# A change to a kernel

A Trainium2 kernel in raw Bass. Each change is traced through the code before it is run; then its result is given, and at the end why.

## The inputs

From the reference program:

~~~python
kernel_name = 'mk_perceiver_d1_seqx_r2_88ca54'
~~~

The reference program's inputs, by name, type and shape:

~~~text
x: float32 [8, 64, 512]
ctx_1024: float32 [8, 512, 512]
L0_xattn_w_cq: float32 [512]
L0_xattn_b_cq: float32 []
L0_xattn_w_c: float32 [512]
L0_xattn_b_c: float32 []
L0_xattn_w_q: float32 [512]
L0_xattn_b_q: float32 []
L0_xattn_W_l: float32 [512, 2048]
L0_xattn_b_l: float32 [512]
L0_attn_Wqkv_w: float32 [1536, 512]
L0_attn_Wqkv_b: float32 [1536]
L0_attn_conv_w: float32 [512, 512, 3]
L0_attn_conv_b: float32 [512]
L0_attn_out_w: float32 [512, 512]
L0_attn_out_b: float32 [512]
L0_ffn_gate_w: float32 [14, 512]
L0_ffn_w1: float32 [14, 512, 1024]
L0_ffn_b1: float32 [14, 1024]
L0_ffn_w2: float32 [14, 1024, 512]
L0_ffn_b2: float32 [14, 512]
~~~

## The kernel

This version passes the check below. Parts that the changes do not touch are left out, as marked.

~~~python
from contextlib import ExitStack
import concourse.bass as bass
from concourse import mybir
F32 = mybir.dt.float32
F32R = mybir.dt.float32r
I32 = mybir.dt.int32
U32 = mybir.dt.uint32
BF16 = mybir.dt.bfloat16
ALU = mybir.AluOpType
ACT = mybir.ActivationFunctionType
AX = mybir.AxisListType
P = 128
B, S = 8, 64
D = 512
Q = 512
KT = D // P
N = B * S
NT = N // P
H, DH = 16, 32
HR = P // DH
E, F = 14, 1024
# ... lines 22 to 34 left out
def perceiver_kernel(nc, t, out):
    ctx = ExitStack()
    with ctx:
# ... lines 38 to 49 left out
        before = sb("before", [P, P])
# ... lines 51 to 60 left out
        qkv_b = sb("qkv_b", [P, 3 * KT]); conv_b = sb("conv_b", [P, KT])
# ... lines 62 to 73 left out
        conv = w1_tiles[:, KT:4 * KT, :]
# ... lines 75 to 85 left out
        qT = A1[:, 0:2048].rearrange("p (k n) -> p k n", k=KT)
        kT = A1[:, 2048:4096].rearrange("p (k n) -> p k n", k=KT)
# ... lines 88 to 140 left out
        slot = sb("slot", [P, E])
        slot_c = sb("slot_c", [P, 2, E]); key = sb("key", [P, E, MORE]); base_slot = sb("base_slot", [P, 1])
        slot_k = sb("slot_k", [P, 2, NT]); slot_i = sb("slot_i", [P, 2, NT], I32)
        rank = sb("rank", [P, 2]); rel = sb("rel", [P, 2, NT]); early = sb("early", [P, 2, NT]); wgot = sb("wgot", [P, 2, NT])
        G = FT // 2
        w2_hi = [wqkv_lo_flat[:, 0:G * D], c_hi[:, :, :].rearrange("p k n -> p (k n)")[:, 0:G * D]]
        h_hi = A2r[:, 1024:2048].rearrange("p (u f n) -> p u f n", u=2, f=G)
        h_lo = A2r[:, 3072:5120].rearrange("p (u f n) -> p u f n", u=2, f=FT)[:, :, 0:G, :]
        c_hi_flat = c_hi[:, :, :].rearrange("p k n -> p (k n)")
        c_raw_flat = c_raw[:, :, :].rearrange("p k n -> p (k n)")
        ahead = [[wqkv_lo_flat[:, 0:F], wqkv_lo_flat[:, F:2 * F], A2r[:, 0:F], A2r[:, F:2 * F]],
                 [c_hi_flat[:, 0:F], c_hi_flat[:, F:2 * F],
                  w1_lo[:, 1, 2 * F:3 * F], w1_lo[:, 1, 3 * F:4 * F]]]
        ahead_raw = [[wqkv_flat[:, 0:F], wqkv_flat[:, F:2 * F], A2[:, 0:F], A2[:, F:2 * F]],
                     [c_raw_flat[:, 0:F], c_raw_flat[:, F:2 * F],
                      w1[:, 1, 2 * F:3 * F], w1[:, 1, 3 * F:4 * F]]]
        ahead_hi = [[wqkv_lo_flat[:, (2 + k) * F:(3 + k) * F] for k in range(KT)],
                    [w1_lo[:, 0, 0:F], w1_lo[:, 0, F:2 * F], w1_hi[:, 1, 2 * F:3 * F], w1_hi[:, 1, 3 * F:4 * F]]]
        spread_rows = (attT[:, :, :], att[:, :].rearrange("p (t n) -> p t n", t=NT))
        slots_c = A2[:, 4096:4096 + 2 * (NT - 1) * E].rearrange("p (c t e) -> p c t e", c=2, t=NT - 1)
        bm, bv = (A2[:, at:at + OVER * E * MORE].rearrange("p (o i) -> p o i", o=OVER) for at in (4096, 4608))
        cnt = c2q[:, 3 * P:3 * P + NT * 2 * E].rearrange("p (t e) -> p t e", t=NT)
        blk_f = sb("blk_f", [P, 2, MAX_BLOCKS]); blk_i = sb("blk_i", [P, 2, MAX_BLOCKS], I32)
        steps = sb("steps", [P, 4])
        np_f = sb("np_f", [P, 4]); np_s = sb("np_s", [P, 2]); pairs_i = sb("pairs_i", [P, 2], I32)
        b1_sb = sb("b1_sb", [P, 2, FT])
        banks = ctx.enter_context(nc.psum_tensor("banks", [P, 8, 512], F32))
        pb = [banks[:, i, :] for i in range(8)]
        Z = pb[0:4]
        SC, TR, CQ, MI = pb[4:8]
        FB, PT, TB, PS, PO = pb[0:2], pb[2:4], pb[4], banks[:, 5:7, :], pb[7]
        LG = pb[7][:, 2 * P:2 * P + E]
        CNT = pb[5]
        HALF = (pb[4][:, 0:D // 2], pb[5][:, 0:D // 2])
        HP, HT, XT, YP = (pb[0:2], pb[2:4]), pb[4:6], pb[6], pb[7]
        XF = pb[2:4]
        x_in = [sem(f"x_in{n}") for n in range(NT)]
        qkv_high, qk_low, c_low = map(sem, ("qkv_high", "qk_low", "c_low"))
        wl_high, wl_low = sem("wl_high"), sem("wl_low")
        part_high = [sem(f"part_high{q}") for q in range(4)]; part_low = [sem(f"part_low{q}") for q in range(4)]
        conv_high, conv_low, pool_low, o_low = map(sem, ("conv_high", "conv_low", "pool_low", "o_low"))
        part_taken = sem("part_taken")
        q2c_taken, widths_in, score_params_in = sem("q2c_taken"), sem("widths_in"), sem("score_params_in")
        first_psum = sem("first_psum")
        wqkv_in, conv_in, wo_in, params_in = map(sem, ("wqkv_in", "conv_in", "wo_in", "params_in"))
        ctxT_in, ctxN_in = sem("ctxT_in"), sem("ctxN_in")
        wl_in = [sem(f"wl_in{i}") for i in range(4)]
        wl_first_in = [sem(f"wl_first_in{i}") for i in range(2)]
        w1_in, w2_in, b1_in = ([sem(f"{w}_in{u}") for u in range(2)] for w in ("w1", "w2", "b1"))
        consts, pool_step = sem("consts"), sem("pool_step")
        dve_step = sem("dve_step")
        normed, var_ready, root_ready = sem("normed"), sem("var_ready"), sem("root_ready")
        cT_psum, cT_ready, cw_ready = sem("cT_psum"), sem("cT_ready"), sem("cw_ready")
        s_psum, nmax_ready, exp_done, r_psum = map(sem, ("s_psum", "nmax_ready", "exp_done", "r_psum"))
        aT_psum, aT_ready, cq_psum, c2q_ready = map(sem, ("aT_psum", "aT_ready", "cq_psum", "c2q_ready"))
        c2qT_psum, c2qT_ready, cc_ready = map(sem, ("c2qT_psum", "c2qT_ready", "cc_ready"))
        m_ready, mT_psum, msub_ready, mexp_done = map(sem, ("m_ready", "mT_psum", "msub_ready", "mexp_done"))
        mn_ready, mn_psum, batt_ready, q2c_psum = map(sem, ("mn_ready", "mn_psum", "batt_ready", "q2c_psum"))
        cqT_ready, z_psum, pads_ready = sem("cqT_ready"), sem("z_psum"), sem("pads_ready")
        v_ready, fill_taken = sem("v_ready"), sem("fill_taken")
        filled = sem("filled")
        vx_in = [sem(f"vx_in{n}") for n in range(NT)]
        half_scored, sc_psum, sub_ready, pexp_done = map(sem, ("half_scored", "sc_psum", "sub_ready", "pexp_done"))
# ... lines 204 to 207 left out
        before_ready, last_psum, last_taken = sem("before_ready"), sem("last_psum"), sem("last_taken")
        count_taken = sem("count_taken")
        lastT_psum, last_ready, slot_row_made = sem("lastT_psum"), sem("last_ready"), sem("slot_row_made")
        sel_ready, count_psum, wsel_ready, wselT_psum = map(sem, ("sel_ready", "count_psum", "wsel_ready", "wselT_psum"))
        slots_ready, blocks_ready, scattered = map(sem, ("slots_ready", "blocks_ready", "scattered"))
        zero_made, rows_zeroed = sem("zero_made"), sem("rows_zeroed")
        gather_turn, spread_ready = sem("gather_turn"), sem("spread_ready")
        ahead_in = [sem(f"ahead_in{i}") for i in range(4)]
        next_in = [sem(f"next_in{u}") for u in range(2)]
        xg_in = [sem(f"xg_in{u}") for u in range(2)]
        hi_ready, lo_ready, xT_hi = sem("hi_ready"), sem("lo_ready"), sem("xT_hi")
        xT_psum, xT_ready, h_psum, hpre_ready = map(sem, ("xT_psum", "xT_ready", "h_psum", "hpre_ready"))
        hT_psum, gelu_done, y_psum = map(sem, ("hT_psum", "gelu_done", "y_psum"))
        y_taken = sem("y_taken")
        gelu_half, h_high, h_low = sem("gelu_half"), sem("h_high"), sem("h_low")
        w2_high, w2_low = sem("w2_high"), sem("w2_low")
        y_free = [sem(f"y_free{u}") for u in range(2)]
        y_gathered = [[sem(f"y_gathered{n}_{c}") for c in range(2)] for n in range(NT)]
        half_psum, half_taken = sem("half_psum"), sem("half_taken")
        clipped, out_stored = sem("clipped"), sem("out_stored")
        final_ready, final_last = sem("final_ready"), sem("final_last")
        block = ctx.enter_context(nc.Block())
        def tile(n):
            return slice(n * P, (n + 1) * P)
        def turn_bank(l, n):
            return TB if l == 2 else Z[n] if l == 1 or n >= 2 else (TR, CQ)[n]
        def out_bank(w):
# ... lines 235 to 243 stand in the diff
        def pieces(part, n):
            return parts_ahead[:, n - 1] if part == 0 and n else parts[:, part]
        def source(part, n):
            return (cT[:, :, tile(n)], c2qT, ccT, cqT)[part]
        def sixth(i):
            return slice(D * i // 2, D * (i + 1) // 2)
        def sixth_hi(i):
            return qkv_hi[i // 2][:, :, D * (i % 2) // 2:D * (i % 2 + 1) // 2]
        def wl_half(i):
            at = KT * WL_ORDER[i // 2] + KT * (i % 2) // 2
            return slice(at, at + KT // 2)
        WL_ORDER = (0, 3, 1, 2)
        def pair_count(eng):
            eng.wait_ge(blocks_ready, 1)
            return eng.value_load(pairs_i[0:1, 0:1], min_val=E // 2, max_val=MAX_BLOCKS // 2)
        def expert_of(eng, b):
            return eng.value_load(blk_i[0:1, 0, bass.ds(b, 1)], min_val=0, max_val=E - 1)
        def rows_of(eng, b):
            return eng.value_load(blk_i[0:1, 1, bass.ds(b, 1)], min_val=0, max_val=ROW_BLOCKS - 1)
        @block.sync
        def _(sp):
            def load_x(n):
                sp.dma_start(x_res[:, n, :], t["x"][tile(n), :]).then_inc(x_in[n], 16)
            def load_ctxT(n):
                if n:
                    sp.wait_ge(s_psum, n)
                for j in range(2):
# ... lines 271 to 298 left out
            sp.dma_start(conv, t["convT"].rearrange("(k p) n -> p k n", p=P)).then_inc(conv_in, 16)
# ... lines 300 to 305 left out
            sp.wait_ge(filled, piece("v", 3) + 1)
# ... lines 307 to 310 left out
            sp.wait_ge(filled, len(FILLS))
# ... lines 312 to 362 left out
        def _(act):
# ... lines 364 to 366 left out
            for dst, src in ((wcq, "wcqT"), (wq, "wqT")):
                act.dma_start(dst[:, :], t[src]).then_inc(widths_in, 16)
# ... lines 369 to 371 left out
            def copy_cT(l, n):
                act.wait_ge(cT_psum, NT * l + n + 1)
                nc.scalar.activation((c_hi if l == 1 else cT)[:, :, tile(n)], turn_bank(l, n)[:, :].rearrange(
                    "p (k n) -> p k n", k=KT), ACT.Copy).then_inc(cT_ready, 1)
            def widen_first():
                act.wait_ge(widths_in, 32)
                act.wait_ge(cT_ready, 1)
                for k in range(KT):
                    nc.scalar.activation(cwT[:, k, tile(0)], cT[:, k, tile(0)], ACT.Identity, bias=wq[:, k:k + 1],
# ... lines 381 to 384 left out
            def high_part(part, n):
                if part == 0:
                    act.wait_ge(cT_ready, n + 1)
# ... lines 388 to 396 left out
            def exp_scores(n):
# ... lines 398 to 400 left out
                nc.scalar.activation(att[:, :], SC[:, :], ACT.Exp, bias=nmax[:, n:n + 1],
# ... lines 402 to 435 left out
            for i in range(2, 6):
                high_wl(i)
            copy_c2qT(0)
            high_part(1, 0)
            high_part(3, 0)
            high_wl(6)
            high_wl(7)
            exp_scores(1)
            for n in range(1, NT):
                turn_weights(n)
                high_part(2, n - 1)
                exp_maxima(n)
                if n == 2:
                    for i in range(4):
                        high_qkv(i)
                copy_c2qT(n)
                high_part(1, n)
                high_part(3, n)
                if n >= 2:
                    copy_cT(1, n - 2)
                if n + 1 < NT:
                    exp_scores(n + 1)
                if n == NT - 2:
                    act.wait_ge(zero_made, 1)
                    act.dma_start(rows_dram.rearrange("(b p) d -> p b d", p=P),
                                  zero_rows.unsqueeze(1).to_broadcast([P, ROW_BLOCKS, D])).then_inc(rows_zeroed, 16)
            high_part(2, NT - 1)
# ... lines 463 to 481 stand in the diff
                act.wait_ge(sub_ready, m + 1)
                if m >= 2:
                    act.wait_ge(pT_psum, m - 1)
                nc.scalar.activation(prb[:, m % 2], sco[:, m % 2], ACT.Exp, scale=SCALE) \
                    .then_inc(pexp_done, 1)
            def copy_prT(m):
                act.wait_ge(pT_psum, m + 1)
                if m >= 2:
                    act.wait_ge(o_psum, 2 * m - 2)
                for i in range(2):
                    nc.scalar.activation(prT[:, m % 2, 4 * i:4 * i + 4, :],
                                         PT[i][:, :].rearrange("p (c n) -> p c n", n=P),
                                         ACT.Copy).then_inc(pT_ready, 1)
            def high_conv(i):
                if i == 0:
                    act.wait_ge(conv_in, 16)
                tap, ks, tiles = conv_half(i)
                nc.scalar.activation(conv_hi[tap][:, ks, :], conv[:, tiles, :], ACT.Copy).then_inc(conv_high, 1)
            def split_ahead(b, parts):
                for k in parts:
                    act.wait_ge(ahead_in[2 * b + k // 2], 16)
                    nc.scalar.activation(ahead_hi[b][k], ahead_raw[b][k], ACT.Copy).then_inc(hi_ready, 1)
            def split_hi(u, arrived, loaded, parts):
                act.wait_ge(arrived, loaded)
                for k in parts:
                    nc.scalar.activation(w1_hi[:, u, k * F:(k + 1) * F], w1[:, u, k * F:(k + 1) * F],
                                         ACT.Copy).then_inc(hi_ready, 1)
            def exp_logits(n):
                act.wait_ge(top_ready, n + 1)
                nc.scalar.activation(lg[:, n, :], lgc[:, n, :], ACT.Exp, bias=lneg[:, n:n + 1],
                                     accum_out=lsum[:, n:n + 1]).then_inc(lexp_done, 1)
                nc.scalar.activation(top2[:, n, :], top[:, n, 0:2], ACT.Exp, bias=lneg[:, n:n + 1]) \
                    .then_inc(lexp_done, 1)
            take(0)
            copy_cT(1, NT - 2)
            take(1)
            high_qkv(4)
            high_qkv(5)
            take(2)
# ... lines 521 to 528 stand in the diff
            take(piece("qk", 1, 4))
            exponentials(1)
            take(piece("qk", 1, 6))
            copy_prT(0)
            take(piece("v", 1))
            for i in range(2, 6):
                high_conv(i)
            take(piece("v", 2))
            copy_prT(1)
            exponentials(2)
# ... lines 539 to 554 stand in the diff
                nc.scalar.activation(sd[:, n:n + 1], mv[:, n, 1:2], ACT.Sqrt, bias=eps[:, 0:1]) \
                    .then_inc(root_ready, 1)
            copy_prT(2 * NT - 3)
            exponentials(2 * NT - 2)
            split_ahead(1, range(2))
            copy_prT(2 * NT - 2)
            copy_cT(2, 0)
            exponentials(2 * NT - 1)
            root(1)
            copy_prT(2 * NT - 1)
            copy_cT(2, 1)
            root(2)
            copy_cT(2, 2)
            act.wait_ge(o_psum, 4 * NT)
            split_ahead(1, range(2, KT))
            root(3)
            copy_cT(2, 3)
            for n in range(NT):
                exp_logits(n)
            def gelu(b, u, loaded, first=False):
                act.wait_ge(hT_psum, b + 1)
                for f in range(FT):
                    if f == 0:
                        act.wait_ge(b1_in[u], loaded)
                    ins = nc.scalar.activation(hT[:, u, f, :], HT[f // 4][:, tile(f % 4)], ACT.Gelu,
                                               bias=b1_sb[:, u, f:f + 1])
                    if f == G - 1 and not first:
                        ins.then_inc(gelu_half, 1)
# ... lines 583 to 633 left out
        def _(pool):
# ... lines 635 to 638 left out
            nc.gpsimd.affine_select(out=ident[:, :], in_=ident[:, :], pattern=[[-1, P]], compare_op=ALU.not_equal,
                                    fill=1.0, base=0, channel_multiplier=1).then_inc(consts, 1)
            pool.wait_ge(consts, 1)
            nc.gpsimd.affine_select(out=before[:, :], in_=before[:, :], pattern=[[1, P]], compare_op=ALU.is_gt,
                                    fill=0.0, base=0, channel_multiplier=-1).then_inc(consts, 1)
            for j in range(2):
                pool.wait_ge(consts, 2 + j)
                v = causal[S * j:S * (j + 1), :]
                nc.gpsimd.affine_select(out=v, in_=v, pattern=[[-1, S]], compare_op=ALU.is_ge, fill=MASKED,
# ... lines 648 to 657 left out
            for dst, src in ((qkv_b, "qkv_bT"), (conv_b, "conv_bT")):
                pool.dma_start(dst[:, :], t[src]).then_inc(params_in, 16)
# ... lines 660 to 683 left out
            for m in range(2 * NT):
                if m == 2:
                    for i in range(4, 6):
                        pool.wait_ge(conv_high, i + 1)
                        tap, ks, tiles = conv_half(i)
                        nc.gpsimd.tensor_tensor(conv_lo[:, tiles, :], conv[:, tiles, :],
                                                conv_hi[tap][:, ks, :].bitcast(F32), ALU.subtract) \
                            .then_inc(pool_low, 1)
                    pool.wait_ge(filled, piece("v", 3) + 1)
# ... lines 693 to 724 left out
        def _(dve):
# ... lines 726 to 772 left out
            def widen(n):
                dve.wait_ge(cT_ready, n + 1)
# ... lines 775 to 842 left out
            def low_c(n):
                dve.wait_ge(cT_ready, NT + n + 1)
# ... lines 845 to 926 left out
            def softmax(m):
# ... lines 928 to 933 left out
                nc.vector.tensor_tensor(sco[:, u], scores, hmax[:, :].unsqueeze(2).to_broadcast([P, H, S]),
                                        ALU.subtract).then_inc(sub_ready, 1)
# ... lines 936 to 941 left out
            def take_out(m):
                n = m % NT
                dve.wait_ge(o_psum, 2 * m + 2)
                for w in range(2):
                    src = out_bank(w)[:, 2 * P * w:2 * P * (w + 1)].rearrange("p (h b s) -> p h b s", h=2, b=2)
                    bias = qkv_b[:, 2 * KT + w:3 * KT:2].unsqueeze(2).unsqueeze(3).to_broadcast([P, 2, 2, S])
                    if m < NT:
                        dst = o_hi[:, w:KT:2, 2 * n:2 * n + 2, 1:S + 1]
                    else:
                        dst = cT[:, w:KT:2, tile(n)].rearrange("p h (b s) -> p h b s", b=2)
                    nc.vector.tensor_tensor(dst, src, bias, ALU.add).then_inc(o_ready, 1)
                if m >= NT:
                    return
                for w in range(2):
                    dve.wait_ge(o_ready, 2 * m + w + 1)
                    for hp in range(2):
                        k, b = w + 2 * hp, 2 * (n % 2)
                        at = 2 * P * w + P * hp
                        nc.vector.scalar_tensor_tensor(
                            o_lo[n // 2][:, k, b:b + 2, 1:S + 1],
                            out_bank(w)[:, at:at + P].rearrange("p (b s) -> p b s", b=2),
                            qkv_b[:, 2 * KT + k:2 * KT + k + 1],
                            o_hi[:, k, 2 * n:2 * n + 2, 1:S + 1].bitcast(F32), ALU.add, ALU.subtract).then_inc(o_low, 1)
            def low_conv(i):
                dve.wait_ge(conv_high, i + 1)
                tap, ks, tiles = conv_half(i)
                nc.vector.tensor_tensor(conv_lo[:, tiles, :], conv[:, tiles, :], conv_hi[tap][:, ks, :].bitcast(F32),
# ... lines 969 to 972 left out
            def finish(n):
                dve.wait_ge(out_psum, n + 1)
                nc.vector.tensor_tensor(x_res[:, n, :], pb[(len(FILLS) + n) % 2][:, :], x_res[:, n, :], ALU.add) \
                    .then_inc(out_taken, 1)
                dve.wait_ge(out_taken, n + 1)
                norm(n, by_scalar=n > 0)
            every = expert_row[:, :]
            def choose(n):
                dve.wait_ge(lg_psum, n + 1)
                nc.vector.tensor_copy(lgc[:, n, :], LG).then_inc(lg_taken, 1)
# ... lines 983 to 1013 left out
            def place(n):
                pos = cnt[:, n, 0:E]
                link(nc.vector.scalar_tensor_tensor(far[:, :], pos, float(P), beyond[:, :], ALU.is_ge, ALU.mult))
                link(nc.vector.tensor_tensor(slot[:, :], pos, offset[:, :], ALU.add))
                link(nc.vector.tensor_tensor(slot[:, :], slot[:, :], far[:, :], ALU.add))
                link(nc.vector.tensor_tensor(slot_c[:, :, :], oh[:, :, n, :],
                                             slot[:, :].unsqueeze(1).to_broadcast([P, 2, E]), ALU.mult))
# ... lines 1021 to 1075 left out
            def split_lo_ahead(b, parts):
                for k in parts:
                    dve.wait_ge(hi_ready, KT * b + k + 1)
                    nc.vector.tensor_tensor(ahead[b][k], ahead_raw[b][k], ahead_hi[b][k].bitcast(F32),
                                            ALU.subtract).then_inc(lo_ready, 1)
# ... lines 1081 to 1097 left out
            low_conv(0)
            sums(1)
            add_out_bias(1)
            low_conv(1)
            dve.wait_ge(rows_zeroed, 16)
            take_out(0)
            low_conv(2)
            softmax(2)
            low_conv(3)
            sums(2)
            take_out(1)
            softmax(3)
            add_out_bias(2)
            sums(3)
            add_out_bias(3)
            take_out(2)
            split_lo_ahead(0, range(2))
            take_out(3)
            softmax(4)
            split_lo_ahead(0, range(2, 3))
            sums(4)
            split_lo_ahead(0, range(3, KT))
            softmax(5)
            sums(5)
            take_out(4)
            softmax(6)
            sums(6)
# ... lines 1125 to 1143 stand in the diff
            take_counts(2)
            spread(2)
            choose(3)
            take_counts(3)
            spread(3)
# ... lines 1149 to 1155 stand in the diff
                    dve.wait_ge(hT_psum, b)
                for c in range(2):
                    nc.vector.tensor_copy(hpre[:, c * 512:(c + 1) * 512], HP[u][c][:, :]).then_inc(hpre_ready, 1)
            dve.wait_ge(lexp_done, 2 * NT)
            link(nc.vector.reciprocal(lsum[:, :], lsum[:, :]))
            link(nc.vector.tensor_tensor(top2[:, :, :], top2[:, :, :], lsum[:, :].unsqueeze(2)
                                         .to_broadcast([P, NT, 2]), ALU.mult))
            link(nc.vector.tensor_reduce(wsum[:, :], top2[:, :, :], AX.X, ALU.add))
            link(nc.vector.tensor_scalar(wsum[:, :], wsum[:, :], 1e-10, None, ALU.max))
            link(nc.vector.reciprocal(wsum[:, :], wsum[:, :]))
            link(nc.vector.tensor_tensor(wk[:, :, :], top2[:, :, :], wsum[:, :].unsqueeze(2)
                                         .to_broadcast([P, NT, 2]), ALU.mult))
            link(nc.vector.tensor_tensor(wtmp[:, :, :], oh[:, 0], wk[:, :, 0:1].to_broadcast([P, NT, E]), ALU.mult))
            link(nc.vector.tensor_tensor(wsel[:, :, :], oh[:, 1], wk[:, :, 1:2].to_broadcast([P, NT, E]), ALU.mult))
            nc.vector.tensor_tensor(wsel[:, :, :], wsel[:, :, :], wtmp[:, :, :], ALU.add).then_inc(wsel_ready, 1)
            def low_w2(b, u):
                for i in range(2):
                    dve.wait_ge(w2_high, 2 * b + i + 1)
                    at = slice(i * G * D // 2, (i + 1) * G * D // 2)
                    nc.vector.tensor_tensor(w2_lo[:, u, at], w2[:, u, at], w2_hi[u][:, at].bitcast(F32), ALU.subtract) \
                        .then_inc(w2_low, 1)
            def low_h(b, u):
                dve.wait_ge(h_high, b + 1)
                nc.vector.tensor_tensor(h_lo[:, u], hT[:, u, 0:G, :], h_hi[:, u].bitcast(F32), ALU.subtract) \
                    .then_inc(h_low, 1)
            def take_y(b, u, turn):
                dve.wait_ge(y_psum, b + 3)
# ... lines 1183 to 1236 left out
            def close(n):
                y = got[:, n, 0, :]
                dve.wait_ge(last_psum, n + 1)
                link(nc.vector.tensor_tensor(y, pb[n][:, :], cn[:, n, :], ALU.add))
# ... lines 1241 to 1253 left out
        def _(pe):
            mm = nc.tensor.matmul
            def transposes(bank, src):
                for k in range(KT):
                    ins = nc.tensor.transpose(bank[:, tile(k)], src[:, tile(k)], ident[:, :])
# ... lines 1259 to 1302 left out
            def attend(n):
# ... lines 1304 to 1307 left out
                else:
                    pe.wait_ge(cT_ready, 2)
# ... lines 1310 to 1334 left out
            turn_weights(0)
            project_c(2)
            attend(0)
            turn_shares(0)
            project_c(3)
            turn_c2q(0)
            batch_sums(0)
            scores(1)
            row_terms(1)
            for n in range(1, NT):
                if n == 1:
                    project(0, 3)
                    turn_weights(1)
                    project(0, 1, range(2))
                else:
                    turn_weights(n)
                    project(n - 1, 3)
                attend(n)
                turn_shares(n)
                project(n - 1, 1, range(2, KT) if n == 1 else range(KT))
                if n >= 2:
                    turn_normed(1, n - 2)
                turn_c2q(n)
                batch_sums(n)
                if n + 1 < NT:
                    scores(n + 1)
                    row_terms(n + 1)
# ... lines 1362 to 1369 stand in the diff
                    pe.wait_ge(c_low, 2 * n + 2)
                    pe.wait_ge(qk_low, slot[2] // 2 + 1)
                    tokens = slice(2 * P * n, 2 * P * (n + 1))
                    for i in range(2):
                        f = slot[2] + i
                        onto = bank[:, 2 * P * i:2 * P * (i + 1)]
                        for k in range(KT):
                            w_hi = qkv_hi[f // KT][:, k, tile(f % KT)]
                            mm(onto, w_hi, c_hi[:, k, tokens], start=(k == 0), stop=False)
                            mm(onto, w_hi, c_lo[:, k, tokens], start=False, stop=False)
                            ins = mm(onto, wqkv_lo[:, k, tile(f)], c_hi[:, k, tokens], start=False,
                                     stop=(k == KT - 1))
                elif what == "v":
                    pe.wait_ge(c_low, n + 1)
                    pe.wait_ge(pool_low, 2)
                    for k in range(KT):
                        mm(bank[:, :], c_hi[:, k, tile(n)], v_hi[:, k, :], start=(k == 0), stop=False)
                        mm(bank[:, :], c_hi[:, k, tile(n)], wqkv_lo[:, k, 2 * D:3 * D], start=False, stop=False)
                        ins = mm(bank[:, :], c_lo[:, k, tile(n)], v_hi[:, k, :], start=False,
                                 stop=(k == KT - 1))
                else:
                    f = slot[2]
                    pe.wait_ge(o_low, 8 * n + 8)
                    pe.wait_ge(pads_ready, 4 + 2 * n)
                    if n == 0 and f == 0:
                        pe.wait_ge(conv_low, 4)
                        pe.wait_ge(pool_low, 4)
                    onto = bank[:, 2 * P * (f % 2):2 * P * (f % 2 + 1)].rearrange("p (b s) -> p b s", b=4)
                    for tap in CONV_ORDER:
                        for k in range(KT):
                            w_hi = conv_hi[tap][:, k, tile(f)]
                            high = o_hi[:, k, 4 * n:4 * n + 4, tap:tap + S]
                            mm(onto, w_hi, high, start=(tap == CONV_ORDER[0] and k == 0), stop=False)
# ... lines 1403 to 1410 stand in the diff
                if half == 0:
                    if m:
                        pe.wait_ge(sub_ready, m)
                    if m >= NT:
                        last = ("conv", n // 2, KT - 1)
                    else:
                        last = BEFORE[-1] if n < 2 else ("qk", 1, 6)
                    pe.wait_ge(fill_taken, piece(*last) + 1)
                    for b in range(2):
                        mm(PS[:, b, :], ident_bf[:, :], causal_bf[:, :, :].rearrange("p h k -> p (h k)"),
                           start=True, stop=False, skip_group_check=True)
                else:
                    pe.wait_ge(half_scored, m + 1)
                for c in range(KT):
                    for b in range(2):
                        r = 2 * half + b
                        for j in range(2):
                            rows = slice(DH * r, DH * (r + 1))
                            cols = slice(n * P + S * j, n * P + S * (j + 1))
                            at = 2 * P * half + S * c
                            ins = mm(PS[S * j:S * (j + 1), b, at:at + S], qT[rows, c, cols],
                                     kT[rows, c, cols], start=False, stop=True, skip_group_check=True)
                ins.then_inc(sc_psum if half else half_scored, 1)
            def values(m):
                pe.wait_ge(pr_ready, m + 1)
                if m:
                    pe.wait_ge(pT_ready, 2 * m)
                for g in range(2 * HR):
                    ins = nc.tensor.transpose(PT[g // 4][:, tile(g % 4)],
                                              prb[:, m % 2, 2 * g:2 * g + 2, :].rearrange("p h k -> p (h k)"),
                                              ident[:, :])
                ins.then_inc(pT_psum, 1)
# ... lines 1443 to 1448 stand in the diff
                if m < NT:
                    pe.wait_ge(vx_in[n], 32)
                for hp in range(2):
                    for j in range(2):
                        for r in range(HR):
                            for w in range(2):
                                h = HR * (2 * hp + w) + r
                                v = vN if w == j else vX
                                at = 2 * P * w + P * hp + S * j
                                ins = mm(out_bank(w)[DH * r:DH * (r + 1), at:at + S],
                                         v[S * w:S * (w + 1), n, DH * h:DH * (h + 1)],
                                         prT[S * w:S * (w + 1), u, 4 * (r % 2) + 2 * (r // 2) + hp, S * j:S * (j + 1)],
                                         start=True, stop=True)
                ins.then_inc(o_psum, 2)
            def out_project(n):
                g = len(FILLS) + n
                if n >= 2:
                    pe.wait_ge(out_taken, n - 1)
                else:
                    pe.wait_ge(fill_taken, g - 1)
                pe.wait_ge(o_ready, 2 * (NT + n) + 2)
                if n == 0:
                    pe.wait_ge(wo_in, 16)
                for k in range(KT):
                    ins = mm(FB[g % 2][:, :], cT[:, k, tile(n)], wo[:, k, :], start=(k == 0), stop=(k == KT - 1))
                ins.then_inc(out_psum, 1)
            def turn_gate(n):
                pe.wait_ge(normed, 2 * NT + n + 1)
                if n:
                    pe.wait_ge(cT_ready, 2 * NT + n)
                pe.wait_ge(o_ready, 2 * (NT + min(n + 2, NT)))
                transposes(TB, cn[:, n, :]).then_inc(cT_psum, 1)
            def gate_logits(n):
                pe.wait_ge(cT_ready, 2 * NT + n + 1)
                if n:
                    pe.wait_ge(lg_taken, n)
                for k in range(KT):
                    ins = mm(LG, cT[:, k, tile(n)], gate[:, k, :], start=(k == 0), stop=(k == KT - 1))
                ins.then_inc(lg_psum, 1)
            def counts(n):
                pe.wait_ge(sel_ready, n + 1)
                pe.wait_ge(sub_ready, 2 * NT)
                if n:
                    pe.wait_ge(before_ready, n)
                    pe.wait_ge(count_taken, n)
                for i, own in enumerate((before_bf, ones_bf)):
                    at = i * E
                    if n:
                        mm(CNT[:, at:at + E], ones_bf[:, :], sel_before[:, n, :], start=True, stop=False)
                    ins = mm(CNT[:, at:at + E], own[:, :], sel[:, n, :], start=(n == 0), stop=True)
                ins.then_inc(count_psum, 1)
            fill(*BEFORE[0])
            project(NT - 1, 1)
            project(NT - 1, 3)
            turn_normed(1, NT - 2)
            project(NT - 1, 2).then_inc(z_psum, 1)
            fill(*BEFORE[1])
# ... lines 1506 to 1515 stand in the diff
            scores(1, 1)
            fill("qk", 1, 6)
            values(0)
            fill("v", 1)
            outputs(0)
            scores(2, 0)
            fill("v", 2)
            scores(2, 1)
            values(1)
            fill("v", 3)
            outputs(1)
            scores(3, 0)
            scores(3, 1)
            fill("conv", 0, 0)
            values(2)
            fill("conv", 0, 1)
            outputs(2)
            fill("conv", 0, 2)
            values(3)
            fill("conv", 0, 3)
            outputs(3)
            scores(4, 0)
            scores(4, 1)
            fill("conv", 1, 0)
            scores(5, 0)
            fill("conv", 1, 1)
            scores(5, 1)
            fill("conv", 1, 2)
            values(4)
            fill("conv", 1, 3)
            outputs(4)
            def dispatch(n, e):
                pe.wait_ge(spread_ready, n + 1)
                if n == 0 and e == 0:
                    pe.wait_ge(pT_ready, 4 * NT)
                    for i in range(2):
                        mm(XF[i][:, :], zero_bf[:, :], causal_bf[:, :, :].rearrange("p h k -> p (h k)"),
                           start=True, stop=False, skip_group_check=True)
                for k in range(KT):
                    ins = mm(XF[e][:, tile(k)], cn[:, n, tile(k)], spread_rows[e][:, n, :],
                             start=False, stop=(n == NT - 1), skip_group_check=True)
                if n == NT - 1:
                    ins.then_inc(xT_psum, 1)
            scores(6, 0)
            values(5)
            scores(6, 1)
            out_project(0)
            outputs(5)
            scores(7, 0)
            out_project(1)
# ... lines 1566 to 1579 stand in the diff
            gate_logits(2)
            dispatch(0, 0)
            dispatch(0, 1)
            turn_gate(3)
            dispatch(1, 0)
            counts(2)
            gate_logits(3)
            dispatch(1, 1)
            dispatch(2, 0)
            dispatch(2, 1)
            counts(3)
            dispatch(3, 0)
            dispatch(3, 1)
            def turn_x(b, u, loaded):
                pe.wait_ge(xg_in[u], loaded)
                pe.wait_ge(xT_ready, b)
                transposes(XT, xg[:, u, :]).then_inc(xT_psum, 1)
            def hidden(b, u, order=range(KT), done=0):
                pe.wait_ge(xT_ready, b + 1)
                if not isinstance(b, int) or b >= 2:
                    pe.wait_ge(hpre_ready, 2 * b - 2)
                first = isinstance(b, int) and b < 2
                for i, k in enumerate(order):
                    i += done
                    pe.wait_ge(lo_ready, KT * b + i + 1)
                    part = slice(k * F, (k + 1) * F)
                    high = ahead_hi[b][k] if first else w1_hi[:, u, part]
# ... lines 1607 to 1635 left out
            def split_output(onto, b, u, at, width, between=None):
                for f in range(G, FT):
                    if between and f == G + 2:
                        between()
                    mm(onto, hT[:, u, f, :], w2[:, u, f * D + at:f * D + at + width], start=(f == G), stop=False)
                pe.wait_ge(w2_low, 2 * b + 2)
                pe.wait_ge(h_low, b + 1)
                for f in range(G):
                    cols = slice(f * D + at, f * D + at + width)
                    mm(onto, h_hi[:, u, f, :], w2_hi[u][:, cols], start=False, stop=False)
                    mm(onto, h_hi[:, u, f, :], w2_lo[:, u, cols], start=False, stop=False)
                    ins = mm(onto, h_lo[:, u, f, :], w2_hi[u][:, cols], start=False, stop=(f == G - 1))
# ... lines 1648 to 1687 left out
            for n in range(NT):
                if n % 2 == 0:
                    for i in (n, n + 1):
                        mm(pb[i][:, :], wselT[:, i, :], b2_sb[:, :], start=True, stop=False, skip_group_check=True)
                for c in range(2):
# ... lines 1693 to 1696 left out
                    ins = mm(pb[n][:, half], last_wT[:, n, :], ysb[:, 1, half], start=False, stop=True,
# ... lines 1698 to 1735 left out
~~~

## The check

Each version is built for the chip and then run in the instruction-level simulator with its race detector on. The run must end, and the outputs must be finite and agree with the reference within bounds. A version can fail by a data race, a semaphore race, a deadlock, NaN or inf, wrong values, a read of memory that it has not written, or a refusal by the build. The simulator fills memory that was never written with NaN and refuses most reads of bytes that still belong to an earlier tile.

## Change 1, to the kernel above

~~~diff
--- before.py
+++ after.py
@@ -235,9 +235,12 @@
             return TB if w else PO
         BEFORE = [("qk", 0, f) for f in range(0, 2 * KT, 2)]
         FILLS = BEFORE + [("v", 0), ("qk", 1, 0), ("qk", 1, 2), ("qk", 1, 4), ("qk", 1, 6),
-                          ("v", 1), ("v", 2), ("v", 3), ("conv", 0, 1), ("conv", 0, 3), ("conv", 1, 1), ("conv", 1, 3)]
+                          ("v", 1), ("v", 2), ("v", 3)] + [
+                              ("conv", p, k) for p in range(2) for k in range(KT)]
         def piece(*what):
             return FILLS.index(what)
+        def fill_bank(g):
+            return FB[g % 2 if FILLS[g][0] != "conv" else g // 2 % 2]
         def conv_half(i):
             return CONV_ORDER[i // 2], slice(2 * (i % 2), 2 * (i % 2) + 2), slice(
                 KT * CONV_ORDER[i // 2] + 2 * (i % 2), KT * CONV_ORDER[i // 2] + 2 * (i % 2) + 2)
@@ -463,19 +466,21 @@
             def take(g):
                 act.wait_ge(filled, g + 1)
                 what, n = FILLS[g][0:2]
-                bank = FB[g % 2]
+                bank = fill_bank(g)
                 if what == "v":
                     nc.scalar.activation(vN[:, n, :], bank[:, :], ACT.Copy).then_inc(fill_taken, 1)
                     act.wait_ge(fill_taken, g + 1)
                     act.sem_inc(v_ready, 1)
                     return
+                if what == "conv":
+                    f = FILLS[g][2]
+                    nc.scalar.activation(qT[:, f, 2 * P * n:2 * P * (n + 1)],
+                                         bank[:, 2 * P * (f % 2):2 * P * (f % 2 + 1)], ACT.Identity,
+                                         bias=conv_b[:, f:f + 1]).then_inc(fill_taken, 1)
+                    return
                 for i in range(2):
-                    if what == "conv":
-                        f = FILLS[g][2] - 1 + i
-                        dst, bias = qT[:, f, 2 * P * n:2 * P * (n + 1)], conv_b[:, f:f + 1]
-                    else:
-                        f = FILLS[g][2] + i
-                        dst, bias = (qT if f < KT else kT)[:, f % KT, 2 * P * n:2 * P * (n + 1)], qkv_b[:, f:f + 1]
+                    f = FILLS[g][2] + i
+                    dst, bias = (qT if f < KT else kT)[:, f % KT, 2 * P * n:2 * P * (n + 1)], qkv_b[:, f:f + 1]
                     ins = nc.scalar.activation(dst, bank[:, 2 * P * i:2 * P * (i + 1)], ACT.Identity, bias=bias)
                 ins.then_inc(fill_taken, 1)
             def exponentials(m):
@@ -521,8 +526,8 @@
             take(3)
             copy_cT(1, NT - 1)
             take(piece("v", 0))
+            take(piece("qk", 1, 0))
             exponentials(0)
-            take(piece("qk", 1, 0))
             take(piece("qk", 1, 2))
             high_conv(0)
             high_conv(1)
@@ -539,16 +544,20 @@
             take(piece("v", 3))
             exponentials(3)
             copy_prT(2)
+            take(piece("conv", 0, 0))
             take(piece("conv", 0, 1))
             split_ahead(0, range(2))
             copy_prT(3)
             split_ahead(0, range(2, 3))
+            take(piece("conv", 0, 2))
             take(piece("conv", 0, 3))
             exponentials(4)
             split_ahead(0, range(3, KT))
+            take(piece("conv", 1, 0))
             take(piece("conv", 1, 1))
             exponentials(5)
             copy_prT(4)
+            take(piece("conv", 1, 2))
             take(piece("conv", 1, 3))
             def root(n):
                 act.wait_ge(var_ready, n)
@@ -1125,19 +1134,18 @@
             take_out(5)
             finish(0)
             softmax(7)
-            split_lo_ahead(1, range(1))
+            take_out(6)
             sums(7)
-            take_out(6)
             finish(1)
             choose(0)
-            split_lo_ahead(1, range(1, 2))
+            split_lo_ahead(1, range(1))
             take_out(7)
             finish(2)
             choose(1)
+            finish(3)
             take_counts(0)
             spread(0)
             place(0)
-            finish(3)
             take_counts(1)
             spread(1)
             choose(2)
@@ -1149,7 +1157,7 @@
             place_rest()
             take_xT(0, 0)
             take_xT(1, 1)
-            split_lo_ahead(1, range(2, KT))
+            split_lo_ahead(1, range(1, KT))
             def take_h(b, u):
                 dve.wait_ge(h_psum, b + 1)
                 if not isinstance(b, int) or b:
@@ -1362,8 +1370,8 @@
                 project(n - 1, 2).then_inc(z_psum, 1)
             def fill(*slot):
                 what, n = slot[0:2]
-                g = piece("conv", n, slot[2] | 1) if what == "conv" else piece(*slot)
-                bank = FB[g % 2]
+                g = piece(*slot)
+                bank = fill_bank(g)
                 if g >= 2:
                     pe.wait_ge(fill_taken, g - 1)
                 if what == "qk":
@@ -1403,8 +1411,6 @@
                             mm(onto, w_hi, o_lo[n][:, k, :, tap:tap + S], start=False, stop=False)
                             ins = mm(onto, conv_lo[:, KT * tap + k, tile(f)], high, start=False,
                                      stop=(tap == CONV_ORDER[-1] and k == KT - 1))
-                    if f % 2 == 0:
-                        return
                 ins.then_inc(filled, 1)
             def scores(m, half):
                 n = m % NT
@@ -1443,6 +1449,8 @@
             def outputs(m):
                 n, u = m % NT, m % 2
                 pe.wait_ge(pT_ready, 2 * m + 2)
+                if m >= 2 * NT - 2:
+                    pe.wait_ge(cT_ready, m + 3)
                 if m:
                     pe.wait_ge(o_ready, 2 * m)
                     pe.wait_ge(o_low, 4 * min(m, NT))
@@ -1506,10 +1514,10 @@
             fill(*BEFORE[2])
             fill(*BEFORE[3])
             turn_normed(1, NT - 1)
+            fill("v", 0)
             scores(0, 0)
-            fill("v", 0)
+            fill("qk", 1, 0)
             scores(0, 1)
-            fill("qk", 1, 0)
             fill("qk", 1, 2)
             scores(1, 0)
             fill("qk", 1, 4)
@@ -1566,14 +1574,14 @@
             scores(7, 1)
             values(6)
             turn_gate(0)
-            gate_logits(0)
             outputs(6)
             out_project(2)
+            gate_logits(0)
             values(7)
             turn_gate(1)
-            gate_logits(1)
             outputs(7)
             counts(0)
+            gate_logits(1)
             out_project(3)
             turn_gate(2)
             counts(1)
~~~

### Trace

**Step 1. The hunks, in order.**
1. `FILLS` gets one entry per conv tile (8, formerly 4). `fill_bank(g)` uses `g // 2 % 2` for conv, `g % 2` otherwise. Banks `pb[0]`, `pb[1]`.
2. `take(g)` copies a single 256-column half for conv and increments `fill_taken` per half.
3. ACT: `take(piece("qk", 1, 0))` moves before `exponentials(0)`.
4. ACT: takes of conv tiles 0 and 2 are added for each p.
5. DVE: `take_out(6)` moves before `sums(7)`, `finish(3)` before `take_counts(0)`, and the `split_lo_ahead(1, ...)` calls shift later.
6. DVE: the last `split_lo_ahead` covers `range(1, KT)`.
7. PE `fill`: `g = piece(*slot)`, `bank = fill_bank(g)`.
8. PE `fill`: the early return on even f goes, so every conv tile increments `filled`.
9. `outputs`: a `cT_ready` wait of m + 3 for m = 6, 7.
10. PE: `fill("v", 0)` moves before `scores(0, 0)`, and `fill("qk", 1, 0)` before `scores(0, 1)`.
11. PE: `gate_logits(0)` moves after `out_project(2)`, `gate_logits(1)` after `outputs(7)` and `counts(0)`.

**Step 2. Indices and totals.** BEFORE is 0..3, v0 is 4, qk1 is 5..8, v1..v3 are 9..11, conv is 12..19, so `len(FILLS)` is 20. Conv banks: g 12, 13 use bank 0; 14, 15 bank 1; 16, 17 bank 0; 18, 19 bank 1. `out_project(0)` has g = 20, bank 0, and waits for `fill_taken` 19, which covers takes 0..18 and so 16 and 17. `out_project(1)` uses bank 1 and waits for 20, covering 18 and 19. `finish` reads `pb[(20 + n) % 2]`, the same bank. The parity agrees with the old length of 16.

**Step 3. Reuse of a conv bank.** g = 12 waits for `fill_taken` 11, so take 10, the last bank-0 user, is done. g = 14 goes to bank 1 and waits for 13, covering takes 0..12, so take 11 is past. g = 16 goes to bank 0 and waits for 15, covering takes through 14, so 12 and 13 are past. Moving on to a new bank is therefore safe.

**Step 4. Does anything separate the two tiles within one bank?** g = 13 writes `bank[:, 256:512]` of `pb[0]` and waits only for `fill_taken` 12, meaning takes 0..11. Take 12 is not covered. Take 12 waits for `filled` 13 and reads `bank[:, 0:256]` of the same `pb[0]` on ACT.

On PE the order is `fill("conv", 0, 0)`, `values(2)`, `fill("conv", 0, 1)`. On ACT it is `exponentials(3)`, `copy_prT(2)`, `take(12)`. `copy_prT(2)` waits for `pT_psum` 3, which `values(2)` raises. Thus `take(12)` becomes eligible just as PE moves into fill 13.

The other waits of fill 13 are `o_low` 8 and `pads_ready` 4. The first comes from DVE and neither count follows from ACT's take 12. Nothing in PE's queue between the two fills waits on `fill_taken` 13. `values(2)` waits on `pr_ready` 3 and `pT_ready` 4, both reached by work ahead of take 12. ACT's read of bank 0 and PE's write of bank 0 are unordered, on all 128 partitions.

**Step 5. Do disjoint columns excuse this?** The Trainium skill's PSUM page states that a TensorE write and a ScalarE read in one bank and quadrant collide even at disjoint columns, with an error and wrong read data, and that guarding must be by bank. Previously the even tile returned without incrementing `filled`, so one take read both halves after both were written. That exclusion has gone. The pairs (14, 15), (16, 17) and (18, 19) have the same form: g = 15 waits for 14, covering takes through 13, not 14.

**Step 6. Accumulation bits.** Fill 13's `start=True` clears bits across the bank, but tile 12's group is already complete and its data bytes stay. No value is lost by the clear itself.

**Step 7. Bank 7 after the gate moves.** `LG` is `pb[7]` columns 256 up, and `PO` is `pb[7]`, where `outputs` writes columns 0..255. `gate_logits(0)` follows `out_project(2)`, whose wait is `o_ready` 14, so `take_out(6)` has finished; that access is ordered.

`choose(0)` then reads `LG` on DVE. On PE, `values(7)`, `turn_gate(1)` and `outputs(7)` follow. `outputs(7)` waits for `pT_ready` 16, `cT_ready` 10, `o_ready` 14 and `o_low` 16. `turn_gate(1)` needs `normed` 10, from `finish(1)`, which DVE runs before `choose(0)`. None of these covers `choose(0)`'s copy. Formerly `gate_logits(1)`, with its wait on `lg_taken` 1, stood ahead of `outputs(7)`. This is a second unordered pair in one bank.

A third pair is `gate_logits(1)`, now after `outputs(7)`: it waits for `cT_ready` 10 and `lg_taken` 1, while `take_out(7)` on DVE reads `PO` later than `choose(0)`. `o_ready` 16 is awaited only afterwards, in `out_project(3)`.

**Step 8. The `TB` bank.** `outputs(6)` writes `pb[4]`, which `copy_cT(2, 0)` reads. The new wait of 9 equals 2·NT + 1, so the copy is past; `outputs(7)` waits for 10, which is `copy_cT(2, 1)`. These two lines replace the `cT_ready` waits lost with `gate_logits`.

**Step 9. Any cycle?** `outputs(6)` needs `copy_cT(2, 0)`, which ACT issues ahead of `exponentials(7)`; that needs `turn_gate(0)`, earlier on PE. `take_out(6)` before `sums(7)` therefore progresses. `choose(1)` needs `gate_logits(1)`, which needs `choose(0)`. `finish(3)` needs `out_project(3)`, whose `out_taken` 2 and `o_ready` 16 come from earlier DVE work. `counts(1)` needs `count_taken` 1, after `finish(3)`, and stands after `out_project(3)` on PE. No cycle shows. `softmax` and `sums` bodies are partly left out.

**Step 10. Early moves.** `fill("v", 0)`, g = 4, waits for `fill_taken` 3, and `fill("qk", 1, 0)`, g = 5, for 4. ACT takes both before `exponentials(0)`, so the counts stay in order. The conv destinations in `qT` for p = 0 follow `scores(0)` and `scores(1)` in PE order before fill 12. `scores(4, 0)` waits for `fill_taken` 16, all four p = 0 tiles.

**Step 11. Weighing.** No deadlock or missing write appears. The earliest fault is ACT reading tile 12 from `pb[0]` while PE writes tile 13 there, made likely because `values(2)` releases both. The two bank-7 pairs come later. The forecast is a data race in the form of a PSUM bank conflict. The remaining doubt is whether the detector counts disjoint columns of one bank.

Verdict before the run: it fails with a data race (chance of passing: 22 in 100).

### Result

The version failed with a data race.

~~~text
PsumBankConflict: PSUM bank conflict (core 0): Activation READ(banks) and the earlier PE WRITE(banks) both use PSUM bank 0, partitions 0-31, and nothing orders them: the earlier instruction is PE instruction #881 and engine Activation is only synchronized with PE instructions through #860.
Prior Instruction I-3171 :  PE Matmult out=[dt.float32@banks_set+256:[[4096, 128], [1, 256]]] in=[dt.float32r@A2r_set+7200:[[8256, 128], [66, 4], [1, 64]], dt.float32r@w1_lo_set+3200:[[8192, 128], [1, 128]]] start_tensor_calc=False stop_tensor_calc=False tile_size=(128, 128) tile_position=(0, 0) 
Current Instruction I-521 : ACT Activation wait:S[filled]>=13 out=[dt.float32@A1_set:[[8192, 128], [1, 256]]] in=[dt.float32@banks_set:[[4096, 128], [1, 256]], dt.float32@conv_b_set:[[4, 128], [1, 1]], 1, 0] func=ActivationFunctionType.Identity  update:S[fill_taken]++1
~~~

## Trying a fix

Step 4 found it: PE #881 is tile 13 writing bank 0 at column 256, while ACT's take of tile 12 waits only for `filled` 13. Alternating banks gives each tile the existing wait. Step 7's two bank-7 pairs need `lg_taken` 1 and `o_ready` 16.

~~~diff
--- before.py
+++ after.py
@@ -241,5 +241,5 @@
             return FILLS.index(what)
         def fill_bank(g):
-            return FB[g % 2 if FILLS[g][0] != "conv" else g // 2 % 2]
+            return FB[g % 2]
         def conv_half(i):
             return CONV_ORDER[i // 2], slice(2 * (i % 2), 2 * (i % 2) + 2), slice(
@@ -1452,4 +1452,6 @@
                 if m >= 2 * NT - 2:
                     pe.wait_ge(cT_ready, m + 3)
+                if m == 2 * NT - 1:
+                    pe.wait_ge(lg_taken, 1)
                 if m:
                     pe.wait_ge(o_ready, 2 * m)
@@ -1491,4 +1493,5 @@
                 if n:
                     pe.wait_ge(lg_taken, n)
+                    pe.wait_ge(o_ready, 4 * NT)
                 for k in range(KT):
                     ins = mm(LG, cT[:, k, tile(n)], gate[:, k, :], start=(k == 0), stop=(k == KT - 1))
~~~

Fill g waits for `fill_taken` g - 1, which covers take g - 2, the previous user of its bank. `choose(0)` precedes `take_out(7)` on DVE and its logits precede `outputs(7)` on PE, so the wait for `lg_taken` 1 should end. `take_out(7)` then supplies `o_ready` 16 before `choose(1)` needs its logits. The waits close no visible cycle. The remaining risk is the moved splits and fills, whose buffers and partners are partly left out. Chance of passing: 82 in 100.

The patched version passed the check.

The pass confirms that alternating banks with the lag of `fill_taken` removes the reported conflict; no chip ran the patched version. The patch cures the fault and keeps one take per conv tile. It gives up two overlaps in bank 7: `outputs(7)` with the `LG` copy in `choose(0)`, and `gate_logits(1)` with `take_out(7)`. No run tested these two added waits alone, so their need rests on the printed lines.

## Why change 1 failed

Some wait must order a TensorE write against a ScalarE read of the same bank and quadrant, whichever columns each touches; here the lag wait on `fill_taken` stops one take short, and take 12 waits only for `filled` 13. The message names bank 0 and partitions 0-31, and the Trainium skill's PSUM page guards by bank and quadrant, not by address. Before the change the even tile returned without an increment, and one take read both halves after both were written. On a chip, a TensorE write that overlaps in time with a ScalarE read of the same bank and quadrant ends with status 1004, and the read mostly returns wrong data.

The trace in hindsight. Step 4 decided it and holds. The result settles step 11's doubt: disjoint columns of one bank do count.

Step 7's two pairs in bank 7 never appeared in a message, since the check stopped at bank 0 first. The printed waits bear them out, except that lines that raise counts awaited ahead of `gate_logits(1)`, such as `normed`, `pr_ready` and `sel_ready`, are left out. The patched version orders both, but no run shows it failing without those waits. Step 9's freedom from cycles rests partly on left-out `sums`, `norm` and `softmax` lines; the patched version, with its two further waits, ran to the end.

To carry over. When a shared completion count is split so that each half of a PSUM bank is signalled and drained alone, check that some wait orders the drain of one half against the write of the other, or put the halves in different banks: disjoint columns of one bank and quadrant give no protection between TensorE and ScalarE.
